# Vector-engine schedule of the FFN forward loop: first tiles split from the steady state, with tile 1 reordered

A Trainium2 kernel in raw Bass, reviewed for correctness before it was run.

## The reference

~~~python
import numpy as np
import jax
import jax.numpy as jnp
def _softmax(x, axis=-1):
    return jax.nn.softmax(x, axis=axis)
def _gelu(x):
    return jax.nn.gelu(x, approximate=True)
def _silu(x):
    return jax.nn.silu(x)
def _sigmoid(x):
    return jax.nn.sigmoid(x)
def _layernorm(x, axis=-1, eps=1e-05):
    m = jnp.mean(x, axis=axis, keepdims=True)
    v = jnp.var(x, axis=axis, keepdims=True)
    return (x - m) / jnp.sqrt(v + eps)
def _scatter_add(tgt, idx, src, axis=0):
    return tgt.at[idx].add(src)
def _segment_sum(src, seg, n):
    return jax.ops.segment_sum(src, seg, n)
kernel_name = 'mk_flamingo_gated_d1_seqx_r4_6f3e2f'
def setup_inputs(seed: int=0):
    np.random.seed(seed)
    _w = jnp.asarray
    def _rec_inputs():
        import jax
        import jax.numpy as jnp
        _rk = jax.random.key(seed)
        x = -0.0002928 + 1 * jax.random.normal(jax.random.fold_in(_rk, 1), (4, 512, 512), jnp.float32)
        _lenS = 512 - jax.random.randint(jax.random.fold_in(_rk, 7), (4,), 0, max(1, 512 // 4) + 1, jnp.int32)
        _lenS2 = 64 - jax.random.randint(jax.random.fold_in(_rk, 8), (4,), 0, max(1, 64 // 4) + 1, jnp.int32)
        _ctx_512P = jax.random.normal(jax.random.fold_in(_rk, 11), (4, 16, 128), jnp.float32)
        _ctx_512c = jax.random.dirichlet(jax.random.fold_in(_rk, 511), 0.3 * jnp.ones((16,), jnp.float32), (4, 64))
        _ctx_512t = jnp.einsum('bsk,bkd->bsd', _ctx_512c, _ctx_512P)
        _ctx_512t = _ctx_512t * jax.lax.rsqrt(jnp.mean(jnp.square(_ctx_512t)) + 1e-12) * 0.953939
        ctx_512 = 0.000227908 + 0.99994 * (_ctx_512t + 0.3 * jax.random.normal(jax.random.fold_in(_rk, 611), (4, 64, 128), jnp.float32))
        _g = jax.random.normal(jax.random.fold_in(_rk, 9001), (2, 1), jnp.float32)
        _g = jnp.sign(_g) * jnp.maximum(jnp.abs(_g), 1.0) + (_g == 0) * 1.0
        g_xattn = _g[0]
        g_ffn = _g[1]
        return (x, ctx_512, g_xattn, g_ffn)
    x, ctx_512, g_xattn, g_ffn = _rec_inputs()
    def _L0_xattn_setup():
        import jax, jax.numpy as jnp
        import numpy as np
        B, S, L = (2, 256, 256)
        DIM_Q, H, K, D_C, D_CQ, R = (512, 16, 128, 128, 384, 64)
        def _rope_tables(seq_len, dim, dtype):
            inv_freq = 1.0 / 10000.0 ** (jnp.arange(0, dim, 2, dtype=dtype) / dim)
            t = jnp.arange(seq_len, dtype=dtype)
            freqs = t[:, None] * inv_freq[None, :]
            sin = jnp.repeat(jnp.sin(freqs), 2, axis=-1)
            cos = jnp.repeat(jnp.cos(freqs), 2, axis=-1)
            return (sin, cos)
        def _rotate_half(x):
            h = x.shape[-1] // 2
            return jnp.concatenate([-x[..., h:], x[..., :h]], axis=-1)
        key = jax.random.key(seed)
        ks = jax.random.split(key, 8)
        s_in = 1.0 / np.sqrt(DIM_Q)
        s_k = 1.0 / np.sqrt(K)
        s_cq = 1.0 / np.sqrt(D_CQ)
        s_c = 1.0 / np.sqrt(D_C)
        return {'hidden_q': jax.random.normal(ks[0], (B, S, DIM_Q), jnp.float32), 'kv_c': jax.random.normal(ks[1], (B, L, D_C), jnp.float32), 'Wq': jax.random.normal(ks[2], (H * K, DIM_Q), jnp.float32) * s_in, 'w_kc_q': jax.random.normal(ks[3], (H, K, D_CQ), jnp.float32) * s_k, 'w_kc_kv': jax.random.normal(ks[4], (H, K, D_C), jnp.float32) * s_k, 'W_qr': jax.random.normal(ks[5], (H, D_CQ, R), jnp.float32) * s_cq / np.sqrt(R), 'W_kr': jax.random.normal(ks[6], (H, D_C, R), jnp.float32) * s_c, 'Wo': jax.random.normal(ks[7], (DIM_Q, H * K), jnp.float32) * s_k}
    _L0_xattn_all = _L0_xattn_setup()
    _L0_xattn_in = {k: v for k, v in _L0_xattn_all.items() if k in ('Wq', 'w_kc_q', 'w_kc_kv', 'W_qr', 'W_kr', 'Wo')}
    del _L0_xattn_all
    def _L0_ffn_setup():
        import jax, jax.numpy as jnp
        import numpy as np
        D_MODEL = 512
        HIDDEN = 4 * D_MODEL
        B, S = (2, 1024)
        def bit_linear(x, w, b):
            gamma_x = jnp.clip(jnp.max(jnp.abs(x), axis=-1, keepdims=True), 1e-05, None)
            scale_x = 127.0 / gamma_x
            x_dq = jnp.clip(jnp.round(x * scale_x), -128.0, 127.0) / scale_x
            x_ste = x + jax.lax.stop_gradient(x_dq - x)
            gamma_w = jnp.clip(jnp.mean(jnp.abs(w)), 1e-05, None)
            w_dq = jnp.clip(jnp.round(w / gamma_w), -1.0, 1.0) * gamma_w
            w_ste = w + jax.lax.stop_gradient(w_dq - w)
            return jnp.einsum('bsd,hd->bsh', x_ste, w_ste) + b
        key = jax.random.key(seed)
        ks = jax.random.split(key, 7)
        std = 0.02
        return {'x': jax.random.normal(ks[0], (B, S, D_MODEL), dtype=jnp.float32), 'gate_w': jax.random.normal(ks[1], (HIDDEN, D_MODEL), dtype=jnp.float32) * std, 'gate_b': jnp.zeros((HIDDEN,), dtype=jnp.float32), 'val_w': jax.random.normal(ks[2], (HIDDEN, D_MODEL), dtype=jnp.float32) * std, 'val_b': jnp.zeros((HIDDEN,), dtype=jnp.float32), 'out_w': jax.random.normal(ks[3], (D_MODEL, HIDDEN), dtype=jnp.float32) * std, 'out_b': jnp.zeros((D_MODEL,), dtype=jnp.float32)}
    _L0_ffn_all = _L0_ffn_setup()
    _L0_ffn_in = {k: v for k, v in _L0_ffn_all.items() if k in ('gate_w', 'gate_b', 'val_w', 'val_b', 'out_w', 'out_b')}
    del _L0_ffn_all
    return {'x': x, 'ctx_512': ctx_512, 'g_xattn': g_xattn, 'g_ffn': g_ffn, 'L0_xattn_Wq': _L0_xattn_in['Wq'], 'L0_xattn_w_kc_q': _L0_xattn_in['w_kc_q'], 'L0_xattn_w_kc_kv': _L0_xattn_in['w_kc_kv'], 'L0_xattn_W_qr': _L0_xattn_in['W_qr'], 'L0_xattn_W_kr': _L0_xattn_in['W_kr'], 'L0_xattn_Wo': _L0_xattn_in['Wo'], 'L0_ffn_gate_w': _L0_ffn_in['gate_w'], 'L0_ffn_gate_b': _L0_ffn_in['gate_b'], 'L0_ffn_val_w': _L0_ffn_in['val_w'], 'L0_ffn_val_b': _L0_ffn_in['val_b'], 'L0_ffn_out_w': _L0_ffn_in['out_w'], 'L0_ffn_out_b': _L0_ffn_in['out_b']}
def reference(x, ctx_512, g_xattn, g_ffn, L0_xattn_Wq, L0_xattn_w_kc_q, L0_xattn_w_kc_kv, L0_xattn_W_qr, L0_xattn_W_kr, L0_xattn_Wo, L0_ffn_gate_w, L0_ffn_gate_b, L0_ffn_val_w, L0_ffn_val_b, L0_ffn_out_w, L0_ffn_out_b):
    import jax
    import jax.numpy as jnp
    def _L0_xattn_ref(hidden_q, kv_c, Wq, w_kc_q, w_kc_kv, W_qr, W_kr, Wo):
        import jax, jax.numpy as jnp
        import numpy as np
        B, S, L = (2, 256, 256)
        DIM_Q, H, K, D_C, D_CQ, R = (512, 16, 128, 128, 384, 64)
        def _rope_tables(seq_len, dim, dtype):
            inv_freq = 1.0 / 10000.0 ** (jnp.arange(0, dim, 2, dtype=dtype) / dim)
            t = jnp.arange(seq_len, dtype=dtype)
            freqs = t[:, None] * inv_freq[None, :]
            sin = jnp.repeat(jnp.sin(freqs), 2, axis=-1)
            cos = jnp.repeat(jnp.cos(freqs), 2, axis=-1)
            return (sin, cos)
        def _rotate_half(x):
            h = x.shape[-1] // 2
            return jnp.concatenate([-x[..., h:], x[..., :h]], axis=-1)
        b, s, _ = hidden_q.shape
        l = kv_c.shape[1]
        q_hk = (hidden_q @ Wq.T).reshape(b, s, H, K)
        q_big = jnp.einsum('bshk,hkq->bshq', q_hk, w_kc_q)
        sin, cos = _rope_tables(l, D_C, kv_c.dtype)
        kv_rope = kv_c * cos[None] + _rotate_half(kv_c) * sin[None]
        q_r = jnp.einsum('bshq,hqr->bhsr', q_big, W_qr)
        k_r = jnp.einsum('bld,hdr->bhlr', kv_rope, W_kr)
        scores = jnp.einsum('bhsr,bhlr->bhsl', q_r, k_r)
        attn = jax.nn.softmax(scores, axis=-1)
        ctx_c = jnp.einsum('bhsl,bld->bhsd', attn, kv_rope)
        ctx_lat = jnp.einsum('bhsd,hkd->bshk', ctx_c, w_kc_kv)
        out = ctx_lat.reshape(b, s, H * K) @ Wo.T
        return out
    def _L0_ffn_ref(x, gate_w, gate_b, val_w, val_b, out_w, out_b):
        import jax, jax.numpy as jnp
        import numpy as np
        D_MODEL = 512
        HIDDEN = 4 * D_MODEL
        B, S = (2, 1024)
        def bit_linear(x, w, b):
            gamma_x = jnp.clip(jnp.max(jnp.abs(x), axis=-1, keepdims=True), 1e-05, None)
            scale_x = 127.0 / gamma_x
            x_dq = jnp.clip(jnp.round(x * scale_x), -128.0, 127.0) / scale_x
            x_ste = x + jax.lax.stop_gradient(x_dq - x)
            gamma_w = jnp.clip(jnp.mean(jnp.abs(w)), 1e-05, None)
            w_dq = jnp.clip(jnp.round(w / gamma_w), -1.0, 1.0) * gamma_w
            w_ste = w + jax.lax.stop_gradient(w_dq - w)
            return jnp.einsum('bsd,hd->bsh', x_ste, w_ste) + b
        gate = jax.nn.silu(bit_linear(x, gate_w, gate_b))
        val = bit_linear(x, val_w, val_b)
        return bit_linear(gate * val, out_w, out_b)
    x = x + jnp.tanh(g_xattn[0]) * _L0_xattn_ref(_layernorm(x, axis=-1), ctx_512, L0_xattn_Wq, L0_xattn_w_kc_q, L0_xattn_w_kc_kv, L0_xattn_W_qr, L0_xattn_W_kr, L0_xattn_Wo)
    x = x + jnp.tanh(g_ffn[0]) * _L0_ffn_ref(_layernorm(x, axis=-1), L0_ffn_gate_w, L0_ffn_gate_b, L0_ffn_val_w, L0_ffn_val_b, L0_ffn_out_w, L0_ffn_out_b)
    return x
_drawn_inputs = setup_inputs
def setup_inputs(seed=0):
    import zlib
    import numpy as np
    out = dict(_drawn_inputs(seed))
    spreads = {'L0_ffn_gate_b': (0.0, 0.8), 'L0_ffn_val_b': (0.0, 0.8), 'L0_ffn_out_b': (0.0, 0.1)}
    factors = {'L0_ffn_gate_w': 3.485, 'L0_ffn_val_w': 3.267, 'L0_ffn_out_w': 3.134}
    for name, (base, spread) in spreads.items():
        noise = np.random.default_rng([zlib.crc32(name.encode()), seed]).standard_normal(out[name].shape)
        drawn = base * np.exp(spread * noise) if base else spread * noise
        out[name] = jnp.asarray(drawn.astype(out[name].dtype))
    for name, factor in factors.items():
        out[name] = (out[name] * factor).astype(out[name].dtype)
    return out
~~~

## The kernel before

This version passed the check below.

Parts that the change does not touch are left out, as marked.

~~~python
from contextlib import ExitStack
import numpy as np
import concourse.bass as bass
from concourse import mybir
F32 = mybir.dt.float32
F16 = mybir.dt.float16
BF16 = mybir.dt.bfloat16
I32 = mybir.dt.int32
ALU = mybir.AluOpType
ACT = mybir.ActivationFunctionType
X = mybir.AxisListType.X
RMAX = bass.bass_isa.ReduceOp.max
P = 128
B, S, D = 4, 512, 512
L, DC, R, H, KH = 64, 128, 64, 16, 128
CQ = 384
HID = 2048
NT = B * S // P
TB = S // P
DM = D // P
NJ = H // 2
HC = HID // P
NC = HID // 512
VC = NC - 1
BL = B * L
EPS = 1e-5
ROUND = 1.5 * 2.0 ** 23
XS = 2.0 ** 11
PS = 2.0 ** 14
BS = (2.0 ** 15 / (2 * KH), 2.0 ** 15 / 2)
MAXIMA = 2 * NJ + 4
FIRST = (0, 1, 2, 4, 8)
NM = 3
NU = 8
GATE, VAL, OUT = range(NM)
MATS = (GATE, OUT, VAL)
def build(nc, x, ctx_kv, g_x, g_f, Wq, Wcq, Wckv, Wqr, Wkr, Wo, gw, gb, vw, vb, ow, ob, cos_t, sin_t, out):
    ctx = ExitStack()
    with ctx:
        def sb(name, shape, dt):
            return ctx.enter_context(nc.sbuf_tensor(name, shape, dt))
        def pb(name, shape, dt=F32):
            return ctx.enter_context(nc.psum_tensor(name, shape, dt))
        def sem(name):
            return ctx.enter_context(nc.semaphore(name))
        GA = sb("GA", [P, 2, DM, B, H * L], F16)
        VA = sb("VA", [P, B, 2, NJ, D], F16)
        XA = sb("XA", [P, NT, D], F32)
        RA = sb("RA", [P, 11520], F32)
# ... lines 50 to 171 left out
        def old(t, n):
            return not isinstance(t, int) or t >= n
        def v_bank(j, f):
            return (B45_ if j == NJ - 1 else B01, B23)[f]
        def pairs(eng, lo, hi, step):
            with eng.Fori(lo // 2, hi // 2) as i:
# ... lines 178 to 181 left out
        def _(sp):
# ... lines 183 to 206 left out
            def load_unit(dst, m, i, s, q, landed):
                if m == OUT:
                    sp.dma_start(dst[:, i, :], ow_u[2 * q + s, i]).then_inc(landed[i], 16)
                else:
                    sp.dma_start(dst[:, i, :].rearrange("p (a d) -> p a d", a=2),
                                 (gw_u, vw_u)[m][4 * q + (2 * s + i)]).then_inc(landed[i], 16)
            for b in range(B):
# ... lines 214 to 224 left out
                if b < 2:
                    for t in range(TB * b, TB * b + 2):
                        tile(t, t % 2, t // 2)
                    pairs(sp, TB * b + 2, TB * (b + 1), tile)
                else:
                    pairs(sp, TB * b, TB * (b + 1), tile)
                if b == 2:
# ... lines 232 to 243 left out
        def _(pool):
# ... lines 245 to 263 left out
            def attend(t, s, _, m=None, last=False):
                n = 2 * (t - TB)
                if m is not None:
                    below_half(n, m, 0)
                if not last:
                    rstd(t + 2, s)
                pool.wait_ge(a_rec, t + 1)
                p = prob[:, s, :].rearrange("p (h l) -> p h l", h=H)
                pool.tensor_tensor(p, p, rsum[:, s, :].unsqueeze(2).to_broadcast((P, H, L)), ALU.mult).then_inc(a_prob, 1)
                if m is not None:
                    below_half(n + 1, m, 1)
            def rstd2(t, s):
# ... lines 276 to 287 left out
            def forward(t, s, _, last=0):
                for c in range(NC):
                    half = slice(512 * (c % 2), 512 * (c % 2) + 512)
                    v = val[:, 2 * s + c // 2, half]
                    if c < NC - 1:
                        pool.wait_ge(f_va, VC * t + c + 1)
                        pool.tensor_tensor(v, v, vb_sb[:, 512 * c:512 * c + 512], ALU.add).then_inc(f_vb, 1)
                        pool.wait_ge(f_vb, VC * t + c + 1)
                    else:
                        pool.wait_ge(f_vl, t + 1)
                    pool.wait_ge(f_silu, NC * t + c + 1)
                    if c == 0 and old(t, 2):
                        pool.wait_ge(f_hq, 2 * t - 2)
                    pool.tensor_tensor(hid[:, s, 512 * c:512 * c + 512], gate[:, 2 * s + c // 2, half], v, ALU.mult)\
                        .then_inc(f_h, 1)
                    if c == 1:
                        pool.wait_ge(f_xm, t + 1)
                        pool.tensor_tensor(XA[:, t, :], XA[:, t, :], tob, ALU.add).then_inc(f_xb, 1)
                        if last < 1 and old(t, 1):
                            rstd2(t + 2, s)
            pool.wait_ge(f_xm, 1)
# ... lines 309 to 317 left out
        def _(act):
# ... lines 319 to 353 left out
            for n in range(2 * H):
# ... lines 355 to 357 left out
                act.activation(GA[:, 0, 2 * q:2 * q + 2, :, h * L:h * L + L].rearrange("p m b l -> p (m b) l"),
                               src.rearrange("p (k l) -> p k l", l=L), ACT.Copy, scale=scl[:, 0:1]).then_inc(g_high, 1)
                if n % 3 == 2 and n < 26:
                    k = n // 3
                    if k % 2 == 0:
# ... lines 363 to 392 left out
            def prob_high(t, s):
                for i in range(2):
                    act.wait_ge(a_pT, 2 * t + i + 1)
                    if old(t, 2) and i == 0:
                        act.wait_ge(a_pv, t - 1)
                    act.activation(probT[:, s, 0, 4 * i:4 * i + 4].rearrange("p j n -> p (j n)"), B23[:, i, :],
# ... lines 399 to 402 left out
            def unit_place(t, m, i, s, q):
                act.wait_ge(u_T, 2 * t + i - 2 * TB + 1)
                src = B7[:, :].bitcast(BF16)
                if m == OUT:
                    dst = w2T[:, 8 * i:8 * i + 8, bass.ds(P * (2 * q + s), P)]
                    src = src.rearrange("p (c n) -> p c n", c=8)
                else:
                    dst = (wgT, wvT)[m][:, q, :, 256 * (2 * s + i):256 * (2 * s + i) + 256]
                    src = src.rearrange("p (m n) -> p m n", m=DM)
# ... lines 412 to 418 left out
            def attend(t, s, h, b=0, last=False):
# ... lines 420 to 424 left out
                elif b:
                    before = MATS[b - 1], q if s else q - 1
                if old(t, 1):
                    prob_high(t - 1, 1 - s)
# ... lines 429 to 435 left out
                act.activation(prob[:, s, :], prob[:, s, :], ACT.Exp, scale=scl[:, 2:3]).then_inc(a_exp, 1)
                if isinstance(t, int) and t == 0:
                    v_high_part(NJ - 1, 1)
                if b < NM:
# ... lines 440 to 458 left out
            def hidden_place(t, s):
                for i in range(2):
                    act.wait_ge(f_hT, 2 * t + i + 1)
                    if old(t, 2) and i == 0:
                        act.wait_ge(f_o, t - 1)
                    act.activation(hqT[:, s, 8 * i:8 * i + 8].rearrange("p c n -> p (c n)"),
                                   B23[:, i, :].bitcast(BF16), ACT.Copy).then_inc(f_hTc, 1)
            def hidden_whole(t, s):
                for q in range(2):
                    act.wait_ge(f_hr, 2 * t + q + 1)
                    if old(t, 2) and q == 0:
                        act.wait_ge(f_hT, 2 * t - 2)
                    half = slice(1024 * q, 1024 * q + 1024)
                    act.activation(hq[:, s, half], hid[:, s, half], ACT.Copy, bias=-ROUND).then_inc(f_hq, 1)
            def forward(t, s, i, last=False):
                for c in range(NC):
# ... lines 475 to 478 left out
                    if c < NC - 1:
                        act.wait_ge(f_v, NC * t + c + 1)
                        if old(t, 2) and c == 0:
                            act.wait_ge(f_h, NC * t - NC)
                        act.activation(val[:, 2 * s + c // 2, half], B45[c % 2][:, :], ACT.Copy, scale=am[:, s, 5:6])\
                           .then_inc(f_va, 1)
                    if c == (1 if old(t, 2) else 2) and not last and old(t, 1):
                        x_whole(t + 1, 1 - s)
                    if c == 1:
# ... lines 488 to 499 left out
        def _(pe):
# ... lines 501 to 616 left out
            def scores(t, s, b, half):
                if half == 0:
                    pe.wait_ge(a_xTl, t + 1)
                    if old(t, 1):
                        pe.wait_ge(a_sub, t)
                    else:
                        pe.wait_ge(v_low, 2 * NJ - 3)
                n = 0
# ... lines 625 to 641 left out
            def mix(t, s, b, i):
                if old(t, 2) and i == 0:
                    pe.wait_ge(a_x1, t - 1)
                pe.wait_ge(a_pTl, 2 * t + i + 1)
                for j in range(4 * i, 4 * i + 4):
                    for n, (pp, vp) in enumerate(((0, 0), (0, 1), (1, 0))):
                        mm = pe.matmul(B45[s][:, :], probT[:, s, pp, j, :], VA[:, b, vp, j, :],
                                       start=(j == 0 and n == 0), stop=(j == NJ - 1 and n == 2))
                if i:
                    mm.then_inc(a_pv, 1)
            def turn_unit(t, m, i):
                n = 2 * (t - TB) + i
                pe.wait_ge(u_tern, n + 1)
                if old(n, 1):
                    pe.wait_ge(u_w, n)
                if isinstance(t, int) and t % TB == TB - 1 and t < NT - 1 and i == 0:
                    pe.wait_ge(u_gam, t // TB + 1)
                o = B7[:, :].bitcast(BF16)
                for k in range(8):
                    if m == OUT:
                        dst = o[:, k * P:(k + 1) * P]
                    else:
                        dst = o[:, (k % 4) * 256 + (k // 4) * P:(k % 4) * 256 + (k // 4) * P + P]
                    mm = pe.transpose(dst, ternary[:, i, k * P:(k + 1) * P], identb[:, :])
# ... lines 666 to 671 left out
            def turn_xq(t):
                pe.wait_ge(f_xq, t + 1)
                if old(t, 1):
                    pe.wait_ge(f_xTc, t)
                else:
                    pe.wait_ge(a_xTl, NT)
                for m in range(DM):
                    mm = pe.transpose(B6[:, 0:256].bitcast(BF16)[:, m * P:(m + 1) * P], xq[:, m * P:(m + 1) * P], identb[:, :])
                mm.then_inc(f_xT, 1)
            def attend(t, s, _, b=0, last=False):
                first = isinstance(t, int) and t % TB == 0
                b1 = b - 1 if first else b
                scores(t, s, b, 0)
                if first and b:
                    sum_units(b - 1)
                if not old(t, 1):
                    values(NJ - 1, 0)
                elif old(t, 2):
                    turn_prob(t - 1, 1 - s)
                scores(t, s, b, 1)
                if not old(t, 1):
                    values(NJ - 1, 1)
                elif not old(t, 2):
                    turn_prob(t - 1, 1 - s)
                if b1 > 0:
# ... lines 697 to 722 left out
            def gate_part(t, s, c):
                if c == 0:
                    pe.wait_ge(f_xTc, t + 1)
                if old(t, 1) or c >= 2:
                    pe.wait_ge(f_gb, NC * t + c - 1)
                else:
                    pe.wait_ge(a_sub, NT)
                product(t, s, c, B01[:, c % 2], wgT, f_g)
            def val_part(t, s, c):
                if not old(t, 1) and c < 2:
                    pe.wait_ge(a_x1, NT - 1 + c)
                elif c == 1:
                    pe.wait_ge(f_vl, t)
                else:
                    pe.wait_ge(f_va, VC * t + max(c - 1, 0))
                product(t, s, c, B45[c % 2], wvT, f_v)
# ... lines 739 to 759 left out
            def forward(t, s, i, last=False):
                gate_val(t, s, 0)
                gate_val(t, s, 1)
                if old(t, 2):
                    project(t - 2, s)
                if old(t, 2) and not last:
                    turn_xq(t + 1)
                gate_val(t, s, 2)
                if old(t, 1) and not old(t, 2):
                    turn_xq(t + 1)
                gate_val(t, s, 3)
# ... lines 771 to 790 left out
        def _(dve):
# ... lines 792 to 803 left out
            for j in range(NJ + 1):
# ... lines 805 to 815 left out
                if j:
                    i = j - 1
                    dve.wait_ge(t_copied, 2 * i + 2)
                    largest(mx_cq[:, 0, i:i + 1], T_sb[:, 2 * i:2 * i + 2, :].rearrange("p h n -> p (h n)"))
            def bound(i, parts):
                dve.wait_ge(m_done, parts)
                dve.tensor_reduce(mx[:, 2 * i:2 * i + 1], mx_cq[:, i, :], X, ALU.max).then_inc(s_mx, 1)
                dve.tensor_reduce(mx[:, 2 * i + 1:2 * i + 2], (mx_wq, mx_wo)[i][:, :], X, ALU.max).then_inc(s_mx, 1)
# ... lines 824 to 855 left out
            def v_low_part(j, f):
                dve.wait_ge(v_high, 2 * j + f + 1)
                dve.scalar_tensor_tensor(out=VA[:, 2 * f:2 * f + 2, 1, j, :], in0=v_bank(j, f)[:, :, :],
                                         scalar=scl[:, 1:2], in1=VA[:, 2 * f:2 * f + 2, 0, j, :],
                                         op0=ALU.mult, op1=ALU.subtract).then_inc(v_low, 1)
            def tile_x(t):
                return XA[:, t, :] if old(t, 2) else x_first[t]
            def stats(t, s):
                dve.bn_stats(st6[:, s, :], tile_x(t)).then_inc(a_st, 1)
                dve.wait_ge(a_st, t + 1)
                dve.memset(spare[:, :], 0.0)
                dve.bn_aggr(mv[:, s, :], st6[:, s, :]).then_inc(a_mv, 1)
                dve.wait_ge(a_mv, t + 1)
                dve.tensor_scalar(ve[:, s, :], mv[:, s, 1:2], EPS, XS ** -2, ALU.add, ALU.mult).then_inc(a_ve, 1)
            def norm(t, s):
                dve.wait_ge(a_rs, t + 1)
                if old(t, 1):
                    dve.wait_ge(a_xT, t)
                dve.tensor_scalar(xn, tile_x(t), mv[:, s, 0:1], rs[:, s, :], ALU.subtract, ALU.mult).then_inc(a_xn, 1)
            def x_low(t, s):
                dve.wait_ge(a_xTh, t + 1)
                dve.tensor_tensor(xnT[:, s, 1].rearrange("p m n -> p (m n)"), B6[:, :],
                                  xnT[:, s, 0].rearrange("p m n -> p (m n)"), ALU.subtract).then_inc(a_xTl, 1)
            def prob_low(t, s):
                for i in range(2):
                    dve.wait_ge(a_pTh, 2 * t + i + 1)
                    dve.tensor_tensor(probT[:, s, 1, 4 * i:4 * i + 4].rearrange("p j n -> p (j n)"), B23[:, i, :],
                                      probT[:, s, 0, 4 * i:4 * i + 4].rearrange("p j n -> p (j n)"), ALU.subtract)\
                       .then_inc(a_pTl, 1)
            def tern(t, m, i):
                n = 2 * (t - TB) + i
                dve.wait_ge(u_below, n + 1)
                if old(n, 2):
                    dve.wait_ge(u_T, n - 1)
                dve.scalar_tensor_tensor(out=ternary[:, i, :], in0=unit_p[:, i, :], scalar=gam[:, 2, m:m + 1],
                                         in1=below, op0=ALU.is_gt, op1=ALU.subtract).then_inc(u_tern, 1)
            def add(t, s):
                dve.wait_ge(a_pv, t + 1)
                dve.scalar_tensor_tensor(out=XA[:, t, :], in0=B45[s][:, :], scalar=scl[:, 4:5], in1=XA[:, t, :],
                                         op0=ALU.mult, op1=ALU.add).then_inc(a_x1, 1)
            def tern_before(t, s, b):
                first = isinstance(t, int) and t % TB == 0
                if b - first > 0:
                    tern(t - 1, MATS[b - first - 1], 1)
            def x_stats(t, s, part):
                if part == 0:
                    dve.bn_stats(st6[:, s, :], XA[:, t, :]).then_inc(f_st, 1)
                elif part == 1:
                    dve.wait_ge(f_st, t + 1)
                    dve.memset(spare[:, :], 0.0)
                    dve.bn_aggr(mv[:, s, :], st6[:, s, :]).then_inc(f_mv, 1)
                else:
                    dve.wait_ge(f_mv, t + 1)
                    dve.tensor_scalar(ve[:, s, :], mv[:, s, 1:2], EPS, 1.0, ALU.add, ALU.mult).then_inc(f_ve, 1)
            def x_norm(t, s, part):
                if part == 0:
                    dve.wait_ge(f_rs, t + 1)
                    dve.tensor_scalar(xm, XA[:, t, :], mv[:, s, 0:1], rs[:, s, :], ALU.subtract, ALU.mult).then_inc(f_xm, 1)
                elif part == 1:
                    dve.wait_ge(f_xm, t + 1)
                    dve.tensor_reduce(am[:, s, 0:1], xm, X, ALU.max, apply_absolute_value=True).then_inc(f_am, 1)
                elif part == 2:
                    dve.wait_ge(f_am, 4 * t + 1)
                    dve.tensor_scalar(am[:, s, 1:2], am[:, s, 0:1], EPS, None, ALU.max).then_inc(f_am, 1)
                elif part == 3:
                    dve.wait_ge(f_am, 4 * t + 2)
                    dve.reciprocal(am[:, s, 2:3], am[:, s, 1:2]).then_inc(f_am, 1)
                elif part == 4:
                    dve.wait_ge(f_am, 4 * t + 3)
                    dve.tensor_scalar(am[:, s, 3:4], am[:, s, 2:3], 127.0, None, ALU.mult).then_inc(f_am, 1)
                    dve.tensor_scalar(am[:, s, 4:6], gam[:, 4, 0:2], am[:, s, 1:2], None, ALU.mult).then_inc(f_s, 1)
                elif part == 5:
                    dve.wait_ge(f_am, 4 * t + 4)
                    dve.tensor_scalar(xm, xm, am[:, s, 3:4], ROUND, ALU.mult, ALU.add).then_inc(f_q, 1)
                elif part == 6:
                    dve.wait_ge(f_q, t + 1)
                    if old(t, 1):
                        dve.wait_ge(f_xT, t)
                    dve.tensor_scalar(xq, xm, -ROUND, None, ALU.add).then_inc(f_xq, 1)
            def attend(t, s, _, b=0, last=0):
                if isinstance(t, int) and t % TB == 0 and b:
                    means(b - 1)
                if last == 2:
                    dve.wait_ge(a_xT, NT)
                    for part in range(7):
                        x_norm(0, 0, part)
                if old(t, 1):
                    prob_low(t - 1, 1 - s)
                tern_before(t, s, b)
                p = prob[:, s, :].rearrange("p (h l) -> p h l", h=H)
                for half in range(2):
                    dve.wait_ge(a_sc, 2 * t + half + 1)
                    dve.tensor_reduce(smax[:, s, 8 * half:8 * half + 8],
                                      B01[:, half, :].rearrange("p (h l) -> p h l", l=L), X, ALU.max).then_inc(a_max, 1)
                    if not old(t, 1) and half == 0:
                        v_low_part(NJ - 1, 0)
                dve.wait_ge(a_max, 2 * t + 2)
                if old(t, 2):
                    dve.wait_ge(a_pT, 2 * t - 2)
                dve.tensor_tensor(p, B01[:, :, :].rearrange("p q (h l) -> p (q h) l", l=L),
                                  smax[:, s, :].unsqueeze(2).to_broadcast((P, H, L)), ALU.subtract).then_inc(a_sub, 1)
                if last < 2 and old(t, 1):
                    x_low(t + 1, 1 - s)
                if last < 1:
                    stats(t + 2, s)
                if not old(t, 1):
                    v_low_part(NJ - 1, 1)
                dve.wait_ge(a_exp, t + 1)
                dve.tensor_reduce(ssum[:, s, :], p, X, ALU.add).then_inc(a_sum, 1)
                dve.wait_ge(a_sum, t + 1)
                dve.reciprocal(ssum[:, s, :], ssum[:, s, :]).then_inc(a_inv, 1)
                dve.wait_ge(a_inv, t + 1)
                dve.tensor_scalar(rsum[:, s, :], ssum[:, s, :], PS, None, ALU.mult).then_inc(a_rec, 1)
                if b:
                    tern(t, MATS[b - 1], 0)
                if last < 1:
                    norm(t + 2, s)
                if isinstance(t, int) and t == NT - 3:
                    for k in range(2):
                        for part in range(3):
                            x_stats(k, k, part)
                if old(t, 1):
                    add(t - 1, 1 - s)
            def means(b):
                g = gam[:, :, MATS[b]:MATS[b] + 1]
                dve.wait_ge(u_gsum, b + 1)
                link(dve.tensor_reduce(g[:, 0, :], B7[:, 0:NU], X, ALU.add))
                link(dve.tensor_scalar(g[:, 1, :], g[:, 0, :], 1.0 / (HID * D), 1e-5, ALU.mult, ALU.max))
                link(dve.tensor_scalar(g[:, 2, :], g[:, 1, :], 0.5, None, ALU.mult))
                link(dve.tensor_scalar(g[:, 4, :], g[:, 1, :], 1.0 / 127.0, None, ALU.mult))
                dve.tensor_scalar(g[:, 3, :], g[:, 1, :], -0.5, None, ALU.mult).then_inc(u_gam, 1)
            for j in range(NJ - 1):
                v_low_part(j, 0)
                if j < 2:
                    dve.wait_ge(l_xf[j], 16)
                    stats(j, j)
                v_low_part(j, 1)
                if j in (0, 2):
                    norm(j // 2, j // 2)
                if j in (1, 3):
                    x_low(j // 2, j // 2)
            dve.wait_ge(l_x[0], 16)
            for t in range(TB):
                attend(t, t % 2, 0)
            for b in range(1, B):
                dve.wait_ge(l_x[b], 16)
            for b in range(B):
                if b:
                    attend(TB * b, 0, 0, b=b)
                    attend(TB * b + 1, 1, 0, b=b)
                if 0 < b < B - 1:
                    pairs(dve, TB * b + 2, TB * (b + 1), lambda t, s, h: attend(t, s, h, b=b))
            attend(NT - 2, 0, 0, b=B - 1, last=1)
            attend(NT - 1, 1, 0, b=B - 1, last=2)
            def take(t, s, c):
                if c == 0:
                    dve.wait_ge(f_s, t + 1)
                    if not old(t, 1):
                        dve.wait_ge(l_b, 32)
                    if old(t, 2):
                        dve.wait_ge(f_h, NC * t - NC)
                dve.wait_ge(f_g, NC * t + c + 1)
                dve.scalar_tensor_tensor(out=gate[:, 2 * s + c // 2, 512 * (c % 2):512 * (c % 2) + 512],
                                         in0=B01[:, c % 2, :], scalar=am[:, s, 4:5],
                                         in1=gb_sb[:, 512 * c:512 * c + 512], op0=ALU.mult, op1=ALU.add).then_inc(f_gb, 1)
            def take_val(t, s):
                c = NC - 1
                dve.wait_ge(f_v, NC * t + NC)
                dve.scalar_tensor_tensor(out=val[:, 2 * s + c // 2, 512 * (c % 2):512 * (c % 2) + 512],
                                         in0=B45[c % 2][:, :], scalar=am[:, s, 5:6],
                                         in1=vb_sb[:, 512 * c:512 * c + 512], op0=ALU.mult, op1=ALU.add).then_inc(f_vl, 1)
            def hidden_max(t, s, q):
                dve.wait_ge(f_h, NC * t + 2 * q + 2)
                dve.tensor_reduce(hm[:, s, q:q + 1], hid[:, s, 1024 * q:1024 * q + 1024], X, ALU.max,
                                  apply_absolute_value=True).then_inc(f_hm, 1)
            def quantise_hidden(t, s, part):
                if part == 0:
                    dve.wait_ge(f_hm, 2 * t + 2)
                    dve.tensor_reduce(ah[:, s, 0:1], hm[:, s, :], X, ALU.max).then_inc(f_hs, 1)
                elif part == 1:
                    dve.wait_ge(f_hs, 5 * t + 1)
                    dve.tensor_scalar(ah[:, s, 1:2], ah[:, s, 0:1], EPS, None, ALU.max).then_inc(f_hs, 1)
                elif part == 2:
                    dve.wait_ge(f_hs, 5 * t + 2)
                    dve.reciprocal(ah[:, s, 2:3], ah[:, s, 1:2]).then_inc(f_hs, 1)
                elif part == 3:
                    dve.wait_ge(f_hs, 5 * t + 3)
                    dve.tensor_scalar(ah[:, s, 3:4], ah[:, s, 2:3], 127.0, None, ALU.mult).then_inc(f_hs, 1)
                    dve.tensor_scalar(ah[:, s, 4:5], scl[:, 5:6], ah[:, s, 1:2], None, ALU.mult).then_inc(f_hs, 1)
                elif part == 4:
                    dve.wait_ge(f_hs, 5 * t + 5)
                    for q in range(2):
                        half = hid[:, s, 1024 * q:1024 * q + 1024]
                        dve.tensor_scalar(half, half, ah[:, s, 3:4], ROUND, ALU.mult, ALU.add).then_inc(f_hr, 1)
            def result(t, s):
                dve.wait_ge(f_xb, t + 1)
                dve.wait_ge(f_o, t + 1)
                dve.scalar_tensor_tensor(out=XA[:, t, :], in0=B7[:, :], scalar=ah[:, s, 4:5], in1=XA[:, t, :],
                                         op0=ALU.mult, op1=ALU.add).then_inc(f_x2, 1)
            def forward(t, s, _, last=0):
                def nx(part):
                    if last < 2 and old(t, 1 if part > 2 else 2):
                        x_norm(t + 1, 1 - s, part)
                def qh(part):
                    if old(t, 1):
                        quantise_hidden(t - 1, 1 - s, part)
                def st(part):
                    if last < 1 and old(t, 1):
                        x_stats(t + 2, s, part)
                if old(t, 1):
                    take(t, s, 0)
                nx(0)
                nx(1)
                if old(t, 1):
                    take(t, s, 1)
                nx(2)
                if old(t, 1):
                    if not old(t, 2):
                        hidden_max(0, 0, 0)
                    hidden_max(t - 1, 1 - s, 1)
                nx(3)
                qh(0)
                st(0)
                nx(4)
                qh(1)
                nx(5)
                qh(2)
                st(1)
                nx(6)
                qh(3)
                st(2)
                qh(4)
                take(t, s, 2)
                if old(t, 2):
                    result(t - 2, s)
                take(t, s, 3)
                take_val(t, s)
                if not old(t, 1):
                    for part in range(3):
                        x_norm(2, 0, part)
                if old(t, 1):
                    hidden_max(t, s, 0)
            for part in range(4):
                x_norm(1, 1, part)
            prob_low(NT - 1, 1)
            tern_before(NT, 0, B)
            for part in range(4, 7):
                x_norm(1, 1, part)
            take(0, 0, 0)
            take(0, 0, 1)
            for part in range(3):
                x_stats(2, 0, part)
            add(NT - 1, 1)
            dve.wait_ge(l_ob, 16)
            dve.tensor_scalar(tob, ob_sb, tg[:, 1:2], None, ALU.mult).then_inc(f_tob, 1)
            link(dve.tensor_scalar(scl[:, 5:6], gam[:, 4, OUT:OUT + 1], tg[:, 1:2], None, ALU.mult))
            dve.wait_ge(a_x1, NT)
            for t in range(4):
                forward(t, t % 2, 0)
            pairs(dve, 4, NT - 2, forward)
            forward(NT - 2, 0, 0, last=1)
            forward(NT - 1, 1, 0, last=2)
            hidden_max(NT - 1, 1, 1)
            for part in range(5):
                quantise_hidden(NT - 1, 1, part)
            result(NT - 2, 0)
            result(NT - 1, 1)
_INS = ["x", "ctx_512", "g_xattn", "g_ffn", "L0_xattn_Wq", "L0_xattn_w_kc_q", "L0_xattn_w_kc_kv", "L0_xattn_W_qr",
        "L0_xattn_W_kr", "L0_xattn_Wo", "L0_ffn_gate_w", "L0_ffn_gate_b", "L0_ffn_val_w", "L0_ffn_val_b",
        "L0_ffn_out_w", "L0_ffn_out_b"]
def rope_tables():
    freq = (1.0 / 10000.0 ** (np.arange(0, DC, 2, dtype=np.float32) / DC)).astype(np.float32)
    angle = np.arange(L, dtype=np.float32)[:, None] * freq[None, :]
    cos = np.repeat(np.cos(angle), 2, axis=-1)
    sin = np.repeat(np.sin(angle), 2, axis=-1)
    sin = np.concatenate([-sin[:, :DC // 2], sin[:, DC // 2:]], axis=-1)
    return np.tile(cos, (B, 1)).astype(np.float32), np.tile(sin, (B, 1)).astype(np.float32)
def kernel(**inputs):
    import concourse.bacc as bacc
    from concourse.bass_utils import run_bass_kernel_spmd as run
    nc = bacc.Bacc("TRN2", target_bir_lowering=False, num_devices=1)
    arrays = {name: np.ascontiguousarray(inputs[name]) for name in _INS}
    arrays["rope_cos"], arrays["rope_sin"] = rope_tables()
    args = [nc.dram_tensor(name, a.shape, mybir.dt.from_np(a.dtype), kind="ExternalInput").ap()
            for name, a in arrays.items()]
    out = nc.dram_tensor("out", (B, S, D), F32, kind="ExternalOutput").ap()
    build(nc, *args, out)
    return run(nc, [arrays], core_ids=[0]).results[0]["out"]
~~~

## The change

The change rewrites the Vector engine's `forward` so that tile 0, tile 1 and the steady state each have a written-out order, instead of one sequence guarded by `old(...)` tests. At tile 1 the rest of tile 2's normalisation and quantisation (`nx(3, 4)`, `nx(5, 6)`) moves up between the gate evacuations. `take(t, s, 2)` also moves ahead of the second half of tile 0's hidden maximum. This should give the Tensor engine `xq` for tile 2 and a free gate bank sooner, filling time otherwise spent waiting for Pool's hidden product. Tile 0 and all tiles from 2 on keep their old order.

~~~diff
--- before.py
+++ after.py
@@ -1052,50 +1052,64 @@
                 dve.wait_ge(f_o, t + 1)
                 dve.scalar_tensor_tensor(out=XA[:, t, :], in0=B7[:, :], scalar=ah[:, s, 4:5], in1=XA[:, t, :],
                                          op0=ALU.mult, op1=ALU.add).then_inc(f_x2, 1)
             def forward(t, s, _, last=0):
-                def nx(part):
-                    if last < 2 and old(t, 1 if part > 2 else 2):
-                        x_norm(t + 1, 1 - s, part)
-                def qh(part):
-                    if old(t, 1):
+                def nx(*parts):
+                    if last < 2:
+                        for part in parts:
+                            x_norm(t + 1, 1 - s, part)
+                def qh(*parts):
+                    for part in parts:
                         quantise_hidden(t - 1, 1 - s, part)
-                def st(part):
-                    if last < 1 and old(t, 1):
-                        x_stats(t + 2, s, part)
-                if old(t, 1):
-                    take(t, s, 0)
-                nx(0)
-                nx(1)
-                if old(t, 1):
+                def st(*parts):
+                    if last < 1:
+                        for part in parts:
+                            x_stats(t + 2, s, part)
+                if not old(t, 1):
+                    take(0, 0, 2)
+                    take(0, 0, 3)
+                    take_val(0, 0)
+                    x_norm(2, 0, 0)
+                    x_norm(2, 0, 1)
+                    x_norm(2, 0, 2)
+                    return
+                take(t, s, 0)
+                if not old(t, 2):
+                    nx(3, 4)
                     take(t, s, 1)
-                nx(2)
-                if old(t, 1):
-                    if not old(t, 2):
-                        hidden_max(0, 0, 0)
+                    nx(5, 6)
+                    hidden_max(0, 0, 0)
+                    take(t, s, 2)
+                    hidden_max(0, 0, 1)
+                    qh(0)
+                    st(0)
+                    qh(1)
+                    st(1)
+                    qh(2)
+                    st(2)
+                    qh(3, 4)
+                else:
+                    nx(0, 1)
+                    take(t, s, 1)
+                    nx(2)
                     hidden_max(t - 1, 1 - s, 1)
-                nx(3)
-                qh(0)
-                st(0)
-                nx(4)
-                qh(1)
-                nx(5)
-                qh(2)
-                st(1)
-                nx(6)
-                qh(3)
-                st(2)
-                qh(4)
-                take(t, s, 2)
-                if old(t, 2):
+                    nx(3)
+                    qh(0)
+                    st(0)
+                    nx(4)
+                    qh(1)
+                    nx(5)
+                    qh(2)
+                    st(1)
+                    nx(6)
+                    qh(3)
+                    st(2)
+                    qh(4)
+                    take(t, s, 2)
                     result(t - 2, s)
                 take(t, s, 3)
                 take_val(t, s)
-                if not old(t, 1):
-                    for part in range(3):
-                        x_norm(2, 0, part)
-                if old(t, 1):
-                    hidden_max(t, s, 0)
+                hidden_max(t, s, 0)
             for part in range(4):
                 x_norm(1, 1, part)
             prob_low(NT - 1, 1)
             tern_before(NT, 0, B)
~~~

## The check

The check is the build for the chip, then a run in the instruction-level simulator with its race detector on. The run must end, and the outputs must be finite and agree with the reference within bounds. The ways it can end:

A. it passes
B. a data race: two accesses to the same memory (SBUF, PSUM or DRAM) that nothing orders, a PSUM bank conflict among them
C. a semaphore race: a wait that different increments can meet, or an increment or clear that is not ordered with a wait and can change what the wait sees
D. deadlock or hang: instructions wait on each other for ever, whether the build finds the cycle, the simulator stops, or the run times out
E. NaN or inf turns up in an output or on the way
F. wrong values: finite, but they differ from the reference by more than the check allows
G. a read of memory that was never written or still holds another tile's data, or an access out of bounds
H. the build refuses the kernel: no space, an operand or instruction that the hardware rules do not allow, or a check of the builder such as low-precision accumulation
I. the chip stops the program with an error

## The review, before the run

**What really changes.** For t = 0 the new branch issues `take` 2 and 3, `take_val` and `x_norm(2, 0, 0..2)`, exactly as before. For t >= 2, including the register loop and both `last` values, the sequence is the old one. Only t = 1 (s = 1) differs, so the review is of that trip.

**Counts at t = 1.**
- `take` still runs 0, 1, 2, 3, so `f_gb` means the same to PE and ACT.
- `x_norm(2, 0, 3..6)` keeps its order. `f_am` goes 10, 11, 12 against waits of 10, 11 and 12, and `f_q`, `f_xq` and `f_s` each reach 3.
- `quantise_hidden(0, 0, ·)` and `x_stats(3, 1, ·)` keep their own order, so `f_hs`, `f_hr`, `f_st`, `f_mv` and `f_ve` are unchanged.

**Deadlock.**
- The early `take(1, 1, 2)` needs `f_g` >= 7.
- PE's gate part 2 needs `f_gb` >= 5, which `take(1, 1, 0)` gives.
- The val parts before it need `f_va` >= 3 and `f_vl` >= 1, both from tile 0.
- `hidden_max(0, 0, 1)` needs `f_h` >= 4, which depends on tile 0 only.
- Pool's `rstd2(3, 1)` needs `st(2)`, which needs nothing from Pool's tile 1.
- `turn_xq(2)` gets `f_xq` = 3 earlier than before. No cycle found.

**Buffers found safe.**
- `gate[:, 3, 0:512]` is in its first FFN use, and `f_g` >= 7 puts PE well past attention.
- `B01` is protected by the unchanged `f_gb` waits.
- `xq` is protected by `dve.wait_ge(f_xT, t)`, here 2.
- `xm` is touched only by the Vector engine in the code shown.
- `hid[:, 0]` is rounded only after both maxima.
- `st6`, `mv` and `ve` slot 1 belong to tile 1, whose use ended before `x_norm(1, 1, 0)` completed.

**The doubtful place: `am[:, 0, 4:6]`.** Part 4 of `x_norm(2, 0, ·)` runs `dve.tensor_scalar(am[:, s, 4:6], ...)` with s = 0. That slot still holds tile 0's scales. ACT reads them in `act.activation(val[...], B45[c % 2][:, :], ACT.Copy, scale=am[:, s, 5:6])` for chunks 0, 1 and 2 of tile 0, signalling `f_va` = 1, 2, 3. The write therefore needs `f_va` >= 3 behind it.

No wait on the Vector engine names `f_va`. The old order got it indirectly: `hidden_max(0, 0, 1)` waited for `f_h` >= 4, and Pool's chunk 2 waits `f_va` >= 3 before its product. The steady state still has `hidden_max(t - 1, 1 - s, 1)` ahead of `nx(3)` and `nx(4)`.

In the new t = 1 order, `nx(3, 4)` follows `take(t, s, 0)` directly, before either `hidden_max`. What the Vector engine has then observed:
- `f_v` >= 4 from `take_val(0, 0)`. PE's val part (0, 3) waits `f_va` >= VC*0 + 2 = 2, so chunks 0 and 1 are covered and chunk 2 is not.
- `f_g` >= 5 from `take(1, 1, 0)`. PE's gate part (1, 0) waits `f_xTc` >= 2 and `f_gb` >= 3. The `f_va` >= 3 wait is in `val_part(1, 1, 0)`, which should come after that gate part; the prelude's `take(0, 0, 1)` before `add(NT - 1, 1)` also implies gate before val.
- `f_rs` >= 3, which appears to come from Pool's work before its `forward(0)`.
- `f_xTc` = 2 comes from `x_whole(1, ·)`. The visible call in ACT's `forward` runs only for t >= 1, so this one is almost surely issued before ACT's chunk 2 of tile 0.

Nothing visible orders ACT's third scale read before the overwrite. The Trainium skill's Big Picture page says engines run in parallel and synchronise only through semaphores, so program position on two engines proves nothing. Timing favours the read: several 512-wide Vector operations sit between `take(0, 0, 2)` and `nx(4)`. Values would probably be right, but a detector that follows semaphore order should report the pair.

**Numerics and build rules.** The operations, shapes and operands are the same as before; only their order moves.

What remains uncertain is the hidden bodies of `gate_val` and the ACT and PE preludes, which could carry the missing edge.

Chances: A 19%, B 73%, C 1%, D 4%, E 0.5%, F 1.5%, G 0.5%, H 0.4%, I 0.1%.

Forecast: B

## The result

The version failed with a data race.

~~~text
RaceCondition: Single-core race (core 0)
WRITE(am) without proper synchronization with prior op READ(am) which is Activation instruction #247, but this WRITE is only synchronized with Activation instructions through #245.
Prior Instruction I-1311 : ACT Activation wait:S[f_v]>=3 out=[dt.float32@GA_set+11264:[[16384, 128], [1, 512]]] in=[dt.float32@B45_set:[[1024, 128], [1, 512]], 0, dt.float32@am_set+5:[[16, 128], [1, 1]], 0] func=ActivationFunctionType.Copy  update:S[f_va]++1
Current Instruction I-5113 : DVE TensorScalarPtr out=[dt.float32@am_set+4:[[16, 128], [1, 2]]] in=[dt.float32@gam_set+12:[[15, 128], [1, 2]], dt.float32@am_set+1:[[16, 128], [1, 1]]] op0=AluOpType.mult reverse0=False op1=AluOpType.bypass reverse1=False apply_transpose=False is_tensor_scalar_addr=False is_scalar_tensor_tensor=False is_tensor_tensor_scan=False negate_second_output=False  update:S[f_s]++1
~~~

## The repair

A later version passed the same check. Against the failing version:

~~~diff
--- before.py
+++ after.py
@@ -1068,18 +1068,19 @@
                     take(0, 0, 2)
                     take(0, 0, 3)
                     take_val(0, 0)
                     x_norm(2, 0, 0)
                     x_norm(2, 0, 1)
                     x_norm(2, 0, 2)
                     return
                 take(t, s, 0)
                 if not old(t, 2):
+                    dve.wait_ge(f_va, VC)
                     nx(3, 4)
                     take(t, s, 1)
                     nx(5, 6)
                     hidden_max(0, 0, 0)
                     take(t, s, 2)
                     hidden_max(0, 0, 1)
                     qh(0)
                     st(0)
                     qh(1)
~~~

## Why

**The two accesses.** The current instruction writes two floats at `am_set+4`, with scalar `am_set+1` and input `gam_set+12`. That is the second operation of part 4 in `x_norm`:

`dve.tensor_scalar(am[:, s, 4:6], gam[:, 4, 0:2], am[:, s, 1:2], None, ALU.mult).then_inc(f_s, 1)`

with s = 0. The prior instruction is an ACT copy that waits `S[f_v]>=3` and takes its scale from `am_set+5`. The code waits `f_v >= NC * t + c + 1` with NC = 4, so 3 means t = 0, c = 2. This is the third and last val copy of tile 0, with scale `am[:, 0, 5:6]`.

Tile 0's own write of that slot comes earlier, in the attention part. The next write to `am[:, 0, 4:6]` is tile 2's, from `x_norm(2, 0, 4)`, issued in `forward` at t = 1. Tile 2's scales therefore overwrite tile 0's scale with no order against its last ACT read.

**What ordered them before.** No Vector-engine wait in the printed code of the failing version names `f_va`. The order came through Pool. `hidden_max(0, 0, 1)` waits `f_h >= NC * 0 + 2 * 1 + 2`, which is 4. Pool's fourth increment of `f_h` follows its chunk-2 work, which begins with `pool.wait_ge(f_va, VC * t + c + 1)`, here 3. In the old order both `hidden_max` calls came before `nx(3)` and `nx(4)`, so the overwrite had f_va >= 3 behind it.

**What the change did.** At t = 1 it puts `nx(3, 4)` directly after `take(t, s, 0)`, ahead of both `hidden_max` calls. The Vector engine has by then waited for f_v >= 4 in `take_val(0, 0)`. PE's val part 3 of tile 0 waits f_va >= VC * 0 + 2 = 2, so that covers two ACT copies, not the third. `take(1, 1, 0)` adds f_g >= 5, which brought no wait on the third copy either. The tool says so: the write is synchronised with Activation instructions only through #245, and the read is #247.

The steady-state branch keeps `hidden_max(t - 1, 1 - s, 1)` ahead of `nx(3)`, so the old argument still holds there.

**The repair.** It is one line, `dve.wait_ge(f_va, VC)`, before `nx(3, 4)`, with VC = 3. ACT increments `f_va` on the val copy itself, so the count reaches 3 only once the third copy of tile 0 is complete. The read is then finished before part 4 overwrites the slot. This is a cure: a real edge from the completed reader to the writer. The early position of `nx(3, 4)` is kept, and the repaired version passed.

The repaired version ran to its end, so the wait closed no cycle: the Vector engine has already seen f_v >= 4, and the third copy itself waits only for 3. Moving `nx(4)` back behind `hidden_max(0, 0, 1)` should also restore the order (not run), but `nx(5, 6)` would have to move with it: part 5 waits for the `f_am` increment of part 4, so left in front it would wait for ever.

**Not settled.** The message does not say which instruction #245 is. The run stopped on the ordering, and it does not show whether on a chip the scale would be overwritten before it was read. No timing is shown for either version.

## On a chip

It could do harm: if ACT lagged, tile 0's third val chunk of 512 columns would be scaled with tile 2's factors, giving wrong values without an error. Several Vector operations lie between the point where f_v reached 4 and the overwrite, so the read would probably win. This rests on the code and on the Trainium skill's "Trainium Architecture — The Big Picture", which says the engines run in parallel and synchronise only through semaphores; no chip run is shown.

## The review in hindsight

The review was right, and named the pair that the tool later printed: ACT's chunk-2 scale read of tile 0 against part 4 of `x_norm(2, 0, ·)`.

The deciding step was to ask what had ordered this slot's reuse in the old order. It found that "No wait on the Vector engine names `f_va`" and that the edge ran through `hidden_max(0, 0, 1)`, Pool and `f_h`. It then listed what the Vector engine had waited for at the new place and worked out that f_v >= 4 implies only f_va >= 2.

Three links rested on inference because the bodies are left out: that PE's gate part comes before its val part, where `x_whole(1, ·)` is issued, and that f_rs >= 3 comes from Pool's work before its `forward(0)`. All three were marked as such, and the tool's "through #245" against #247 agrees with them. It also kept apart the likely values and the missing order.

## What to carry to other kernels

When instructions on one engine are reordered, list for each moved write the readers on other engines, and find which wait ordered them before the move. That wait may belong to an unrelated operation several links away, as `hidden_max` did here for the scales in `am`. If the write now comes before that wait, count what the remaining waits imply; being one increment short, 2 against 3, is a race. A direct wait on the reader's own completion semaphore, for a count that includes that read, can restore the order and let the early position stay; check that the new wait closes no cycle.
